# A change to a kernel

A Trainium2 kernel in raw Bass. Each change is traced through the code before it is run; then its result is given, and at the end why.

## The inputs

From the reference program:

~~~python
kernel_name = 'mk_xattn_seq_d2_seqx_r4_2b42ea'
~~~

The reference program's inputs, by name, type and shape:

~~~text
x: float32 [16, 256, 512]
ctx_2048: float32 [16, 256, 512]
mask_BxS2_bf1: bool [16, 256]
L0_xattn_ln1_w: float32 [512]
L0_xattn_ln1_b: float32 [512]
L0_xattn_ln2_w: float32 [512]
L0_xattn_ln2_b: float32 [512]
L0_xattn_maa_x: float32 [512]
L0_xattn_maa_w1: float32 [512, 160]
L0_xattn_maa_w2: float32 [5, 32, 512]
L0_xattn_maa_stack: float32 [5, 512]
L0_xattn_time_decay: float32 [512]
L0_xattn_decay_w1: float32 [512, 64]
L0_xattn_decay_w2: float32 [64, 512]
L0_xattn_faaaa: float32 [32, 16]
L0_xattn_Wr: float32 [512, 512]
L0_xattn_Wk: float32 [512, 512]
L0_xattn_Wv: float32 [512, 512]
L0_xattn_Wg: float32 [512, 512]
L0_xattn_Wo: float32 [512, 512]
L0_xattn_gn_w: float32 [512]
L0_xattn_gn_b: float32 [512]
L0_xattn_ffn_maa_k: float32 [512]
L0_xattn_ffn_maa_r: float32 [512]
L0_xattn_ffn_Wk: float32 [512, 512]
L0_xattn_ffn_Wr: float32 [512, 512]
L0_xattn_ffn_Wv: float32 [512, 512]
L1_xattn_ln1_w: float32 [512]
L1_xattn_ln1_b: float32 [512]
L1_xattn_q_w: float32 [512, 512]
L1_xattn_q_b: float32 [512]
L1_xattn_k_w: float32 [512, 512]
L1_xattn_k_b: float32 [512]
L1_xattn_v_w: float32 [512, 512]
L1_xattn_v_b: float32 [512]
L1_xattn_cproj_w: float32 [512, 512]
L1_xattn_cproj_b: float32 [512]
L1_xattn_ln2_w: float32 [512]
L1_xattn_ln2_b: float32 [512]
L1_xattn_fc_w: float32 [512, 2048]
L1_xattn_fc_b: float32 [2048]
L1_xattn_proj_w: float32 [2048, 512]
L1_xattn_proj_b: float32 [512]
~~~

## The kernel

This version passes the check below. Parts that the changes do not touch are left out, as marked.

~~~python
from contextlib import ExitStack
import concourse.bass as bass
from concourse import mybir
F32 = mybir.dt.float32
F32R = mybir.dt.float32r
U8 = mybir.dt.uint8
ALU = mybir.AluOpType
ACT = mybir.ActivationFunctionType
B, T, E = 16, 256, 512
EC = E // 128
TJ = T // 128
S = 16
MAA, NG, DEC = 32, 5, 64
# ... lines 14 to 22 left out
VB = ["ln1_w", "ln1_b", "q_b", "k_b"]
# ... lines 24 to 29 left out
        self.sem, self.names, self.per = sem, names, len(names)
    def count(self, b, name):
        return b * self.per + self.names.index(name) + 1
def later(b):
    return not isinstance(b, int) or b > 0
def build(nc, x, prev1, prev2, s0, ctxt, mask, vec_a, w_a, maa1, maa2, maa2b, dec1, dec2,
          vec_b, vec_m, w_b, fc_b, rows_b, ident, blocks, sel_in, sel_out, scratch, scratch2, out):
    ctx = ExitStack()
    with ctx:
        def sem(name):
            return ctx.enter_context(nc.semaphore(name))
# ... lines 41 to 45 left out
        idn = sb(ctx, "idn", [128, 128])
        vb = sb(ctx, "vb", [128, len(VB), EC])
        small = sb(ctx, "small", [128, 24])
        banks = [ctx.enter_context(nc.psum_tensor(f"bank{i}", [128, 512], F32)) for i in range(8)]
# ... lines 50 to 118 left out
        halves = ["a", "b"]
        cs = range(EC)
        X_PE = steps("X_PE", ["turn_a", "turn_b", "hid"] + [f"mix{g}{h}" for g in range(NG) for h in halves])
        X_ACT = steps("X_ACT", [f"xn{c}" for c in cs] + ["h1", "h2"])
        X_DVE = steps("X_DVE", ["stat", "mean", "norm", "prev", "shift"] + [f"xx{c}" for c in cs]
                      + [f"mix{g}{c}" for g in range(NG) for c in cs])
        X_POOL = steps("X_POOL", ["eps", "rstd"] + [f"x5{g}{h}" for g in range(NG) for h in halves])
        P_PE = steps("P_PE", ["dh"] + [f"{n}{c}" for c in cs for n in ("zk", "vr")])
        P_ACT = steps("P_ACT", ["dh"] + [f"{n}{c}" for c in cs for n in ("ez", "w", "k", "v", "vhi", "r")])
        P_DVE = steps("P_DVE", [f"vlo{c}" for c in cs])
# ... lines 129 to 134 left out
        elements = [(c, e) for c in cs for e in range(NE)]
# ... lines 136 to 142 left out
        S_POOL = steps("S_POOL", [n for c in cs for q in qs for n in (f"s0{c}{q}", f"rs{c}{q}")])
        S_ACT = steps("S_ACT", [n for c in cs for n in (f"att{c}", f"sq{c}")])
        N_PE = steps("N_PE", [f"var{h}" for h in halves])
        N_ACT = steps("N_ACT", [f"sd{h}" for h in halves])
        N_DVE = steps("N_DVE", [f"{n}{c}" for c in cs for n in ("rstd", "norm", "affine", "gate")])
        K_PE = steps("K_PE", ["wo0", "wo1", "turn_a", "turn_b"] + [f"fk{h}" for h in halves]
                     + ["fr0", "fr1", "fv0", "fv1"])
        K_ACT = steps("K_ACT", [f"xn{c}" for c in cs] + [f"{n}{h}" for h in halves for n in ("relu", "kk")]
                      + ["th0", "th1"])
        K_DVE = steps("K_DVE", ["x10", "x11", "stat", "mean", "norm", "prev", "shift", "xk", "xr"]
# ... lines 153 to 176 left out
        def x_pe1(pe, b):
            pe.wait_ge(X_DVE.sem, X_DVE.count(b, "norm"))
            for h in range(2):
# ... lines 180 to 185 left out
                for c in (2 * h, 2 * h + 1):
                    for j in range(TJ):
                        o = (c % 2) * T + j * 128
                        last = pe.transpose(XB[h][:, o:o + 128], x_t[:, j, c * 128:(c + 1) * 128], idn[:, :])
                last.then_inc(X_PE.sem, 1)
        def x_pe_hid(pe, b):
            pe.wait_ge(X_DVE.sem, X_DVE.count(b, "xx3"))
            pe.wait_ge(X_ACT.sem, X_ACT.count(b, "xn1"))
            for m, (o, n) in enumerate(((0, 128), (T, MAA))):
                for c in cs:
# ... lines 196 to 198 left out
        def x_pe2(pe, b, g):
            if g == 0:
                pe.wait_ge(X_ACT.sem, X_ACT.count(b, "h2"))
            for h in range(2):
                if g:
                    pe.wait_ge(X_DVE.sem, X_DVE.count(b, f"mix{g - 1}{2 * h + 1}"))
                for c in (2 * h, 2 * h + 1):
                    wt = m2[MAA * g:MAA * (g + 1), c * 128:(c + 1) * 128] if g < 4 else m2b[:, c * 128:(c + 1) * 128]
                    hid = h1[MAA * g:MAA * (g + 1), :] if g < 4 else h2[:, :]
                    last = pe.matmul(XB[h][:, (c % 2) * T:(c % 2 + 1) * T], wt, hid, start=True, stop=True)
                last.then_inc(X_PE.sem, 1)
        def x_act1(act, b):
# ... lines 211 to 214 left out
            for c in cs:
# ... lines 216 to 218 left out
        def x_act_hid(act, b):
            if later(b):
                act.wait_ge(X_PE.sem, X_PE.count(b - 1, f"mix{NG - 1}b"))
            act.wait_ge(X_PE.sem, X_PE.count(b, "hid"))
# ... lines 223 to 252 left out
        def x_dve_xx(dve, b):
# ... lines 254 to 256 left out
            for c in cs:
                dve.scalar_tensor_tensor(xx[:, c, :], sx[:, c, :], vcol("maa_x", c), xn[:, c, 1:T + 1],
                                         ALU.mult, ALU.add).then_inc(X_DVE.sem, 1)
        def x_dve2(dve, b, g):
# ... lines 261 to 266 left out
            for c in cs:
                if c % 2 == 0:
                    dve.wait_ge(X_PE.sem, X_PE.count(b, f"mix{g}{halves[c // 2]}"))
# ... lines 270 to 272 left out
        def x_pool1(pool, b):
            if later(b):
                pool.wait_ge(X_DVE.sem, X_DVE.count(b - 1, "norm"))
# ... lines 276 to 287 left out
        def project(pe, bank, half, wt, g, c):
            for i in cs:
# ... lines 290 to 292 left out
        def p_pe(pe, b, c):
            if c == 0:
# ... lines 295 to 297 left out
                for i in cs:
# ... lines 299 to 367 left out
        def g_act(act, b, h, u):
# ... lines 369 to 375 left out
            act.wait_ge(G_PE.sem, G_PE.count(b, f"g{halves[h]}"))
            act.activation(th[:, :, :], PB[h][:, :].rearrange("p (c t) -> p c t", c=2), ACT.Tanh, scale=0.5)\
               .then_inc(G_ACT.sem, 1)
        def g_dve(dve, b, h):
            if later(b):
                dve.wait_ge(N_DVE.sem, N_DVE.count(b - 1, f"gate{2 * h + 1}"))
            dve.wait_ge(G_ACT.sem, G_ACT.count(b, f"th{halves[h]}"))
# ... lines 383 to 495 left out
        def s_act(act, b, c, e):
            if e < BONUS:
                return
            if c == 0:
                if later(b):
                    act.wait_ge(K_PE.sem, K_PE.count(b - 1, "wo1"))
                if later(b):
                    act.wait_ge(N_DVE.sem, N_DVE.count(b - 1, f"norm{EC - 1}"))
# ... lines 504 to 520 left out
        def n_act(act, b, h):
            act.wait_ge(N_PE.sem, N_PE.count(b, f"var{halves[h]}"))
            act.activation(sq[:, 2 * h:2 * h + 2, :], KB[:, :].rearrange("p (c t) -> p c t", c=2), ACT.Sqrt,
                           bias=small[:, 0:1]).then_inc(N_ACT.sem, 1)
        def n_dve(dve, b, c):
            dve.wait_ge(N_ACT.sem, N_ACT.count(b, f"sd{halves[c // 2]}"))
# ... lines 527 to 529 left out
            dve.wait_ge(N_DVE.sem, N_DVE.count(b, f"norm{c}"))
# ... lines 531 to 547 left out
        def k_pe2(pe, b, h):
            if h:
                pe.wait_ge(K_ACT.sem, K_ACT.count(b, "xn1"))
            else:
                pe.wait_ge(K_DVE.sem, K_DVE.count(b, "norm"))
            for c in (2 * h, 2 * h + 1):
                for j in range(TJ):
                    o = (c % 2) * T + j * 128
                    last = pe.transpose(KB[:, o:o + 128], xl[:, j, c * 128:(c + 1) * 128], idn[:, :])
            last.then_inc(K_PE.sem, 1)
        def k_pe_fk(pe, b, h, u):
# ... lines 559 to 565 left out
            for i in cs:
# ... lines 567 to 593 left out
        def k_act1(act, b, h):
# ... lines 595 to 597 left out
            act.wait_ge(K_PE.sem, K_PE.count(b, f"turn_{halves[h]}"))
# ... lines 599 to 601 left out
        def k_act_fk(act, b, h, u):
# ... lines 603 to 608 left out
            act.wait_ge(K_PE.sem, K_PE.count(b, f"fk{halves[h]}"))
            act.activation(kh, KB[:, :].rearrange("p (c t) -> p c t", c=2), ACT.Relu).then_inc(K_ACT.sem, 1)
            act.wait_ge(K_ACT.sem, K_ACT.count(b, f"relu{halves[h]}"))
# ... lines 612 to 646 left out
        def k_dve_xk(dve, b):
# ... lines 648 to 650 left out
            for c in cs:
# ... lines 652 to 654 left out
        def k_dve_xr(dve, b):
# ... lines 656 to 658 left out
            for c in cs:
# ... lines 660 to 672 left out
        def k_pool(pool, b):
            if later(b):
                pool.wait_ge(K_DVE.sem, K_DVE.count(b - 1, "norm"))
# ... lines 676 to 698 left out
        def round_a(eng, p, i, lag):
            def do(name, ahead, *more):
                b = i + ahead
                if name in p and (not isinstance(b, int) or 0 <= b < B):
                    p[name](eng, b, *more)
# ... lines 704 to 706 left out
            for slot in range(-1, len(elements) + lag):
                if 0 <= slot < len(elements):
                    do("S", 0, *elements[slot])
                for name, ahead, *more in SLOTS.get(slot - lag, ()):
                    do(name, ahead, *more)
            for name, ahead, *more in TAIL:
                do(name, ahead, *more)
        def phase_a(eng, p, lag=0):
            def do(name, b, *more):
                if name in p:
                    p[name](eng, b, *more)
            for b in range(2):
# ... lines 719 to 722 left out
                if b:
                    do("proj_in", 0)
                    for c in cs:
# ... lines 726 to 746 left out
            for name, *more in (("wo", 0), ("wo", 1), ("k_stat",), ("k_norm",), ("k_turn", 0), ("k_turn", 1), ("k_shift",), ("k_xk",), ("k_xr",),
                                ("fk", 0), ("fk", 1), ("fr", 0), ("fr", 1), ("fv", 0), ("fv", 1), ("save",)):
                if name in ("wo", "fk", "fr", "fv"):
                    do(name, B - 1, *more, 0)
                    do(name, B - 1, *more, 1)
                    continue
                do(name, B - 1, *more)
        a_done = [X_PE, X_ACT, X_DVE, X_POOL, P_PE, P_ACT, P_DVE, G_PE, G_ACT, G_DVE, S_PE, S_DVE, S_POOL,
                  S_ACT, N_PE, N_ACT, N_DVE, K_PE, K_ACT, K_DVE, K_POOL]
        def end_a(eng):
            for s in a_done:
                eng.wait_ge(s.sem, B * s.per)
            eng.wait_ge(saved, 16 * B)
        ca.close()
        cb = ctx.enter_context(ExitStack())
        WQH = sb(cb, "WQH", [128, 4, EC, E], F32R)
        WQL = sb(cb, "WQL", [128, 4, EC, E], F32R)
        rows = sb(cb, "rows", [128, 2, E])
        mhalf_b = sb(cb, "mhalf_b", [128, TJ])
        h_in = sb(cb, "h_in", [128, TJ, E])
        cx = sb(cb, "cx", [128, EC, T])
        cxh = sb(cb, "cxh", [128, EC, T], F32R)
        cxl = sb(cb, "cxl", [128, EC, T], F32R)
        mk8 = sb(cb, "mk8", [128, T], U8)
        mneg = sb(cb, "mneg", [128, T])
        bstat = sb(cb, "bstat", [128, TJ, 6])
        bmv = sb(cb, "bmv", [128, TJ, 2])
        bve = sb(cb, "bve", [128, TJ])
        brstd = sb(cb, "brstd", [128, TJ])
        hn = sb(cb, "hn", [128, EC, T])
        hnl = sb(cb, "hnl", [128, EC, T], F32R)
        hnh = sb(cb, "hnh", [128, EC, T], F32R)
        qt = sb(cb, "qt", [128, EC, T])
        kt = sb(cb, "kt", [128, EC, T])
        vt = sb(cb, "vt", [128, TJ, E])
        NSC = 4
        sc = sb(cb, "sc", [128, NSC, TJ, T])
        pt = sb(cb, "pt", [128, 2, 2, T])
        mx = sb(cb, "mx", [128, 2, TJ])
        nmx = sb(cb, "nmx", [128, 2, TJ])
        den = sb(cb, "den", [128, 2, TJ])
        rden = sb(cb, "rden", [128, 2, TJ])
        aot = sb(cb, "aot", [128, EC, T])
        aol = sb(cb, "aol", [128, EC, T], F32R)
        aoh = sb(cb, "aoh", [128, EC, T], F32R)
        hb = sb(cb, "hb", [128, TJ, E])
        b_in1 = sem("b_in1")
        m_in = sem("m_in")
        q_in = sem("q_in")
        hc_in = sem("hc_in")
        hb_in = sem("hb_in")
        hid_out = sem("hid_out")
        b_const = sem("b_const")
        split_hi = sem("split_hi")
        split_lo = sem("split_lo")
        hs = range(AH)
        L_PE = steps("L_PE", ["turn_a", "turn_b", "k_a", "q_a", "k_b", "q_b"])
        L_ACT = steps("L_ACT", ["cxh"] + [f"{n}{c}" for c in cs for n in ("hn", "hnh")]
                      + ["k0", "k1", "q0", "q1", "k2", "k3", "q2", "q3"])
        L_DVE = steps("L_DVE", ["stat", "mean", "norm", "cxl", "hnl", "mask"])
        V_PE = steps("V_PE", ["v1", "v0"])
        V_DVE = steps("V_DVE", ["v1", "v0"])
        L_POOL = steps("L_POOL", ["eps", "rstd"])
        TURN, OUT = 3, 4
        A_SLOTS = range(AH + OUT)
        A_PE = steps("A_PE", [n for h in A_SLOTS for n in ([f"s{h}"] if h < AH else [])
                              + ([f"t{h - TURN}"] if 0 <= h - TURN < AH else []) + ([f"o{h - OUT}"] if h >= OUT else [])])
        A_ACT = steps("A_ACT", [n for h in A_SLOTS for n in ([f"p{h - TURN}"] if 0 <= h - TURN < AH else [])
                                + ([f"e{h}"] if h < AH else [])])
        A_DVE = steps("A_DVE", [n for h in A_SLOTS for n in ([f"m{h}", f"n{h}"] if h < AH else [])
                                + ([f"r{h - 1}", f"w{h - 1}"] if 1 <= h <= AH else [])])
        C_PE = steps("C_PE", ["c0", "c1"])
        C_DVE = steps("C_DVE", ["aol_a", "aol_b", "hid0", "hid1"])
        C_ACT = steps("C_ACT", [f"{n}_{h}" for h in halves for n in ("aot", "aoh")])
        C_POOL = steps("C_POOL", ["hb"])
        LB, SB, TBK, OB, CB = banks[0:2], banks[2:4], banks[4], banks[5:7], banks[7]
        def bcol(name, c):
            return vb[:, VB.index(name), c:c + 1]
        def thirds(pe, dst, high, low, moving_high, moving_low, start, stop):
            pe.matmul(dst, high, moving_high, start=start, stop=False)
            pe.matmul(dst, high, moving_low, start=False, stop=False)
            return pe.matmul(dst, low, moving_high, start=False, stop=stop)
        def sp_hc(sp, b):
            if later(b):
                sp.wait_ge(L_DVE.sem, L_DVE.count(b - 1, "mask"))
# ... lines 832 to 847 stand in the diff
                pe.wait_ge(L_DVE.sem, L_DVE.count(b, ("hnl", "cxl")[slot]))
            elif c == 2:
                pe.wait_ge(L_ACT.sem, L_ACT.count(b, f"{'qk'[slot]}1"))
            for i in cs:
                wc = slice(c * 128, (c + 1) * 128)
                last = thirds(pe, LB[slot][:, (c % 2) * T:(c % 2 + 1) * T], WQH[:, slot, i, wc], WQL[:, slot, i, wc],
                              (hnh, cxh)[slot][:, i, :], (hnl, cxl)[slot][:, i, :], i == 0, i == EC - 1)
            if c % 2:
                last.then_inc(L_PE.sem, 1)
        def l_pe_v(pe, b, j, half):
            if half == 0:
                pe.wait_ge(L_ACT.sem, L_ACT.count(b, f"{'qk'[j]}3"))
            for c in (2 * half, 2 * half + 1):
                tok = slice(j * 128, (j + 1) * 128)
                last = thirds(pe, LB[j][:, :], cxh[:, c, tok], cxl[:, c, tok], WQH[:, 2, c, :], WQL[:, 2, c, :],
                              c == 0, c == EC - 1)
            if half:
                last.then_inc(V_PE.sem, 1)
        def l_act(act, b):
            act.wait_ge(hc_in, 48 * b + 48)
# ... lines 868 to 880 stand in the diff
        def l_act_qk(act, b, slot, h):
            if later(b):
                act.wait_ge(A_PE.sem, A_PE.count(b - 1, f"s{8 * h + 7}"))
            act.wait_ge(L_PE.sem, L_PE.count(b, f"{'qk'[slot]}_{halves[h]}"))
            for n in (2 * h, 2 * h + 1):
                act.activation((qt, kt)[slot][:, n, :], LB[slot][:, (n % 2) * T:(n % 2 + 1) * T], ACT.Identity,
                               bias=bcol(("q_b", "k_b")[slot], n)).then_inc(L_ACT.sem, 1)
        def l_dve(dve, b):
            dve.wait_ge(hc_in, 48 * b + 48)
            if later(b):
                dve.wait_ge(L_DVE.sem, L_DVE.count(b - 1, "mean"))
            for j in range(TJ):
                last = dve.bn_stats(bstat[:, j, :], h_in[:, j, :])
            last.then_inc(L_DVE.sem, 1)
            dve.wait_ge(L_DVE.sem, L_DVE.count(b, "stat"))
            if later(b):
                dve.wait_ge(L_POOL.sem, L_POOL.count(b - 1, "eps"))
            alone(dve, passed)
            for j in range(TJ):
                last = dve.bn_aggr(bmv[:, j, :], bstat[:, j, :])
            last.then_inc(L_DVE.sem, 1)
        def l_dve_norm(dve, b):
            dve.wait_ge(L_DVE.sem, L_DVE.count(b, "mean"))
            dve.wait_ge(L_POOL.sem, L_POOL.count(b, "rstd"))
            for j in range(TJ):
                last = dve.tensor_scalar(h_in[:, j, :], h_in[:, j, :], bmv[:, j, 0:1], brstd[:, j:j + 1],
                                         ALU.subtract, ALU.mult)
            last.then_inc(L_DVE.sem, 1)
        def l_dve_low_cx(dve, b):
            if later(b):
                dve.wait_ge(V_PE.sem, V_PE.count(b - 1, "v0"))
            dve.wait_ge(L_ACT.sem, L_ACT.count(b, "cxh"))
            dve.tensor_tensor(cxl[:, :, :], cx[:, :, :], cxh[:, :, :].bitcast(F32), ALU.subtract)\
               .then_inc(L_DVE.sem, 1)
        def l_dve_low(dve, b):
            if later(b):
                dve.wait_ge(L_PE.sem, L_PE.count(b - 1, "q_b"))
            dve.wait_ge(L_ACT.sem, L_ACT.count(b, "hnh3"))
            dve.tensor_tensor(hnl[:, :, :], hn[:, :, :], hnh[:, :, :].bitcast(F32), ALU.subtract)\
               .then_inc(L_DVE.sem, 1)
        def l_dve_mask(dve, b):
            if later(b):
                dve.wait_ge(A_DVE.sem, A_DVE.count(b - 1, f"m{AH - 1}"))
            dve.tensor_scalar(mneg[:, :], mk8[:, :], 0.0, MASKED, ALU.is_equal, ALU.mult).then_inc(L_DVE.sem, 1)
        def l_dve_v(dve, b, j, half):
            if half == 0:
                return
            if j == 1:
                if later(b):
                    dve.wait_ge(A_PE.sem, A_PE.count(b - 1, f"o{AH - 1}"))
            dve.wait_ge(V_PE.sem, V_PE.count(b, f"v{j}"))
            dve.tensor_tensor(vt[:, j, :], LB[j][:, :], rows[:, 0, :], ALU.add).then_inc(V_DVE.sem, 1)
        def l_pool(pool, b):
            if later(b):
                pool.wait_ge(L_DVE.sem, L_DVE.count(b - 1, "norm"))
            pool.wait_ge(L_DVE.sem, L_DVE.count(b, "mean"))
            alone(pool, passed)
            pool.tensor_scalar(bve[:, :], bmv[:, :, 1], 1.0, EPS, ALU.mult, ALU.add).then_inc(L_POOL.sem, 1)
            pool.wait_ge(L_POOL.sem, L_POOL.count(b, "eps"))
            pool.tensor_tensor(brstd[:, :], bve[:, :], mhalf_b[:, :], ALU.pow).then_inc(L_POOL.sem, 1)
        def head(h):
            return h // 4, 32 * (h % 4)
        def a_pe(pe, b, h):
            if h == 0:
                pe.wait_ge(L_ACT.sem, L_ACT.count(b, "q1"))
            if h == AH // 2:
                pe.wait_ge(L_ACT.sem, L_ACT.count(b, "q1"))
            if h == AH // 2:
                pe.wait_ge(L_ACT.sem, L_ACT.count(b, f"q{EC - 1}"))
            if h < AH:
                c, p = head(h)
                if h >= 2:
                    pe.wait_ge(A_DVE.sem, A_DVE.count(b, f"m{h - 2}"))
                else:
                    if later(b):
                        pe.wait_ge(A_DVE.sem, A_DVE.count(b - 1, f"m{AH - 2 + h}"))
                for j in range(TJ):
                    last = pe.matmul(SB[h % 2][:, j * T:(j + 1) * T], qt[p:p + HD, c, j * 128:(j + 1) * 128],
                                     kt[p:p + HD, c, :], start=True, stop=True)
                last.then_inc(A_PE.sem, 1)
            if 0 <= h - TURN < AH:
# ... lines 962 to 968 left out
                for i in range(2):
                    for j in range(TJ):
                        o = i * T + j * 128
                        last = pe.transpose(TBK[:, o:o + 128], sc[:, n % NSC, j, i * 128:(i + 1) * 128], idn[:, :])
                last.then_inc(A_PE.sem, 1)
            if h >= OUT:
# ... lines 975 to 977 left out
                if n == 0:
                    pe.wait_ge(V_DVE.sem, V_DVE.count(b, "v0"))
                if n % (AH // 2) == 0:
                    if later(b):
                        pe.wait_ge(C_ACT.sem, C_ACT.count(b - 1, f"aoh_{halves[c // 2]}"))
# ... lines 983 to 986 left out
        def a_dve(dve, b, h):
            if h < AH:
                dve.wait_ge(A_PE.sem, A_PE.count(b, f"s{h}"))
                if h >= NSC:
                    dve.wait_ge(A_ACT.sem, A_ACT.count(b, f"e{h - NSC}"))
                else:
                    if later(b):
                        dve.wait_ge(A_ACT.sem, A_ACT.count(b - 1, f"e{AH - 1}"))
                if h == 0:
                    dve.wait_ge(L_DVE.sem, L_DVE.count(b, "mask"))
                alone(dve, passed)
                for j in range(TJ):
                    last = dve.tensor_tensor_reduce(out=sc[:, h % NSC, j, :], in0=SB[h % 2][:, j * T:(j + 1) * T],
                                                    in1=mneg[:, :], scale=1.0, scalar=MASKED, op0=ALU.add, op1=ALU.max,
                                                    accum_out=mx[:, h % 2, j:j + 1])
                last.then_inc(A_DVE.sem, 1)
                dve.wait_ge(A_DVE.sem, A_DVE.count(b, f"m{h}"))
                if h >= 2:
                    dve.wait_ge(A_ACT.sem, A_ACT.count(b, f"e{h - 2}"))
                dve.tensor_scalar(nmx[:, h % 2, :], mx[:, h % 2, :], -SCALE, None, ALU.mult).then_inc(A_DVE.sem, 1)
            if 1 <= h <= AH:
                n = h - 1
                dve.wait_ge(A_ACT.sem, A_ACT.count(b, f"e{n}"))
                dve.reciprocal(rden[:, n % 2, :], den[:, n % 2, :]).then_inc(A_DVE.sem, 1)
                dve.wait_ge(A_DVE.sem, A_DVE.count(b, f"r{n}"))
                for j in range(TJ):
                    last = dve.tensor_scalar(sc[:, n % NSC, j, :], sc[:, n % NSC, j, :], rden[:, n % 2, j:j + 1], None,
                                             ALU.mult)
                last.then_inc(A_DVE.sem, 1)
        def a_act(act, b, h):
            if 0 <= h - TURN < AH:
                n = h - TURN
                act.wait_ge(A_PE.sem, A_PE.count(b, f"t{n}"))
                act.activation(pt[:, n % 2], TBK[:, :].rearrange("p (i t) -> p i t", i=2), ACT.Copy).then_inc(A_ACT.sem, 1)
            if h < AH:
                act.wait_ge(A_DVE.sem, A_DVE.count(b, f"n{h}"))
                for j in range(TJ):
                    last = act.activation(sc[:, h % NSC, j, :], sc[:, h % NSC, j, :], ACT.Exp, bias=nmx[:, h % 2, j:j + 1],
                                          scale=SCALE, accum_out=den[:, h % 2, j:j + 1])
                last.then_inc(A_ACT.sem, 1)
        def sp_hb(sp, b):
            if later(b):
                sp.wait_ge(hid_out, 16 * b)
            sp.dma_start(hb[:, :, :], scratch[b].rearrange("(j p) e -> p j e", p=128)).then_inc(hb_in, 16)
        def sp_hid(sp, b):
            sp.wait_ge(C_DVE.sem, C_DVE.count(b, "hid1"))
            sp.dma_start(scratch2[b].rearrange("(j p) e -> p j e", p=128), hb[:, :, :]).then_inc(hid_out, 16)
        def c_pe_out(pe, b, j, half):
            if half == 0:
                if j:
                    pe.wait_ge(C_DVE.sem, C_DVE.count(b, "hid0"))
                else:
                    pe.wait_ge(C_DVE.sem, C_DVE.count(b, "aol_b"))
            for c in (2 * half, 2 * half + 1):
                tok = slice(j * 128, (j + 1) * 128)
                last = thirds(pe, CB[:, :], aoh[:, c, tok], aol[:, c, tok], WQH[:, 3, c, :], WQL[:, 3, c, :],
                              c == 0, c == EC - 1)
            if half:
                last.then_inc(C_PE.sem, 1)
        def c_dve_low(dve, b, h):
            if later(b):
                dve.wait_ge(C_PE.sem, C_PE.count(b - 1, "c1"))
            dve.wait_ge(C_ACT.sem, C_ACT.count(b, f"aoh_{halves[h]}"))
            half = slice(2 * h, 2 * h + 2)
            dve.tensor_tensor(aol[:, half, :], aot[:, half, :], aoh[:, half, :].bitcast(F32), ALU.subtract)\
               .then_inc(C_DVE.sem, 1)
        def c_dve_hid(dve, b, j, half):
            if half == 0:
                return
            if j == 0:
                dve.wait_ge(C_POOL.sem, C_POOL.count(b, "hb"))
            dve.wait_ge(C_PE.sem, C_PE.count(b, f"c{j}"))
            dve.tensor_tensor(hb[:, j, :], CB[:, :], hb[:, j, :], ALU.add).then_inc(C_DVE.sem, 1)
        def c_act(act, b, h):
            if later(b):
                act.wait_ge(C_DVE.sem, C_DVE.count(b - 1, "aol_b"))
            if later(b):
                act.wait_ge(C_PE.sem, C_PE.count(b - 1, "c1"))
            act.wait_ge(A_PE.sem, A_PE.count(b, f"o{AH // 2 * (h + 1) - 1}"))
            for dst in (aot[:, 2 * h:2 * h + 2, :], aoh[:, 2 * h:2 * h + 2, :]):
                act.activation(dst, OB[h][:, :].rearrange("p (c t) -> p c t", c=2), ACT.Copy).then_inc(C_ACT.sem, 1)
        def c_pool(pool, b):
            pool.wait_ge(hb_in, 16 * b + 16)
# ... lines 1070 to 1082 stand in the diff
                b = i + ahead
                if name in p and (not isinstance(b, int) or 0 <= b < B):
                    p[name](eng, b, *more)
            do("hc", 1)
            do("hb", -1)
            for slot in range(AH + OUT + lag):
                if slot < AH + OUT:
                    do("A", 0, slot)
                for name, ahead, *more in B_SLOTS.get(slot - lag, ()):
                    do(name, ahead, *more)
        def phase_b(eng, p, lag=0):
            def do(name, b, *more):
                if name in p:
# ... lines 1096 to 1102 stand in the diff
            for name in ("split", "need"):
                do(name, 1)
            round_b(eng, p, 0, lag)
            round_b(eng, p, 1, lag)
            with eng.Fori(2, B - 1) as i:
                round_b(eng, p, i, lag)
            round_b(eng, p, B - 1, lag)
            for name, *more in (("hb",), ("C_low", 1), ("C_hb",), ("C_out", 0, 0), ("C_out", 0, 1),
                                ("C_out", 1, 0), ("C_out", 1, 1), ("hid",)):
                do(name, B - 1, *more)
        b_done = [V_PE, V_DVE, L_PE, L_ACT, L_DVE, L_POOL, A_PE, A_ACT, A_DVE, C_PE, C_DVE, C_ACT, C_POOL]
        def end_b(eng):
            for s in b_done:
                eng.wait_ge(s.sem, B * s.per)
            eng.wait_ge(hid_out, 16 * B)
        cb.close()
        cc = ctx.enter_context(ExitStack())
        WMH = sb(cc, "WMH", [128, 8, EC, E], F32R)
        WML = sb(cc, "WML", [128, 8, EC, E], F32R)
        vm = sb(cc, "vm", [128, len(VM), EC])
        fcb = sb(cc, "fcb", [128, FC])
        pbias = sb(cc, "pbias", [128, E])
        mhalf_m = sb(cc, "mhalf_m", [128, TJ])
        hm = sb(cc, "hm", [128, TJ, E])
        mstat = sb(cc, "mstat", [128, TJ, 6])
        mmv = sb(cc, "mmv", [128, TJ, 2])
        mve = sb(cc, "mve", [128, TJ])
        mrstd = sb(cc, "mrstd", [128, TJ])
        y = sb(cc, "y", [128, EC, T])
        yh = sb(cc, "yh", [128, EC, T], F32R)
        yl = sb(cc, "yl", [128, EC, T], F32R)
        RING = 3
        gl = sb(cc, "gl", [128, 2, T])
        glh = sb(cc, "glh", [128, RING, T], F32R)
        gll = sb(cc, "gll", [128, RING, T], F32R)
        hp = sb(cc, "hp", [128, TJ, E])
        RAW_AT = (4, 5, 0, 1, 2, 3, 4, 5)
        c_in = sem("c_in")
        quarter6_in = sem("quarter6_in")
        quarter7_in = sem("quarter7_in")
        m_const = sem("m_const")
        hm_in = sem("hm_in")
        hp_in = sem("hp_in")
        stored = sem("stored")
        msplit_hi = sem("msplit_hi")
        msplit_lo = sem("msplit_lo")
        fs = range(FC)
        M_PE = steps("M_PE", ["turn_a", "turn_b"])
        M_ACT = steps("M_ACT", [f"y{c}" for c in cs])
        M_DVE = steps("M_DVE", ["stat", "mean", "norm"])
        M_POOL = steps("M_POOL", ["eps", "rstd"])
        Y_ACT = steps("Y_ACT", ["high"])
        Y_DVE = steps("Y_DVE", ["low"])
        F_PE = steps("F_PE", [f"f{c}" for c in fs])
        F_ACT = steps("F_ACT", [f"g{c}" for c in fs])
        F_DVE = steps("F_DVE", [f"{n}{c}" for c in fs for n in ("high", "low")])
        O_PE = steps("O_PE", [f"o{c}" for c in fs])
        O_DVE = steps("O_DVE", ["out0", "out1"])
        O_POOL = steps("O_POOL", ["hp"])
        MB, FB, PRB = banks[0:2], banks[2:5], banks[5:7]
        OLAG = 2
        NB = len(FB)
        def sp_hm(sp, b):
            if later(b):
                sp.wait_ge(M_PE.sem, M_PE.count(b - 1, "turn_b"))
            sp.dma_start(hm[:, :, :], scratch2[b].rearrange("(j p) e -> p j e", p=128)).then_inc(hm_in, 16)
        def m_dve_stat(dve, b):
            dve.wait_ge(hm_in, 16 * b + 16)
            if later(b):
                dve.wait_ge(M_DVE.sem, M_DVE.count(b - 1, "mean"))
            for j in range(TJ):
                last = dve.bn_stats(mstat[:, j, :], hm[:, j, :])
            last.then_inc(M_DVE.sem, 1)
            dve.wait_ge(M_DVE.sem, M_DVE.count(b, "stat"))
            if later(b):
                dve.wait_ge(M_POOL.sem, M_POOL.count(b - 1, "eps"))
            alone(dve, passed)
            for j in range(TJ):
                last = dve.bn_aggr(mmv[:, j, :], mstat[:, j, :])
            last.then_inc(M_DVE.sem, 1)
        def m_pool(pool, b):
            if later(b):
                pool.wait_ge(M_DVE.sem, M_DVE.count(b - 1, "norm"))
# ... lines 1186 to 1197 left out
        def m_pe(pe, b):
            pe.wait_ge(M_DVE.sem, M_DVE.count(b, "norm"))
            if later(b):
                pe.wait_ge(M_ACT.sem, M_ACT.count(b - 1, "y3"))
            for h in range(2):
                for c in (2 * h, 2 * h + 1):
                    for j in range(TJ):
                        o = (c % 2) * T + j * 128
                        last = pe.transpose(MB[h][:, o:o + 128], hm[:, j, c * 128:(c + 1) * 128], idn[:, :])
                last.then_inc(M_PE.sem, 1)
        def m_act(act, b):
            if later(b):
                act.wait_ge(Y_DVE.sem, Y_DVE.count(b - 1, "low"))
            for c in cs:
                act.wait_ge(M_PE.sem, M_PE.count(b, f"turn_{halves[c // 2]}"))
# ... lines 1213 to 1222 left out
        def f_pe(pe, b, c):
# ... lines 1224 to 1231 left out
            for i in cs:
# ... lines 1233 to 1302 left out
        def round_c(eng, p, i):
            def do(name, ahead, *more):
                b = i + ahead
                if name in p and (not isinstance(b, int) or 0 <= b < B):
                    p[name](eng, b, *more)
            for c in fs:
                if isinstance(i, int) and i == 0:
                    if c % 2 and c < 12 and "part" in p:
                        p["part"](eng, (c + 3) // 2)
                    if c % 2 == 0 and c >= 4 and "need" in p:
                        p["need"](eng, c // 2)
# ... lines 1314 to 1322 left out
        def phase_c(eng, p):
            for name, n in (("hm", 0), ("part", 0), ("M_stat", 0), ("M_norm", 0), ("part", 1), ("M_turn", 0), ("Y", 0),
                            ("need", 1)):
# ... lines 1326 to 1332 left out
        loads_mix = [(seli32, sel_in), (va[:, :, :], vec_a), (idn[:, :], ident),
# ... lines 1334 to 1370 left out
        def _(sp):
# ... lines 1372 to 1382 left out
            phase_b(sp, {"hc": sp_hc, "hb": sp_hb, "hid": sp_hid})
# ... lines 1384 to 1389 left out
        def _(act):
# ... lines 1391 to 1396 left out
            phase_b(act, {"split": act_split, "L_cx": l_act, "L_turn": l_act_turn, "E_qk": l_act_qk, "A": a_act, "C_ao": c_act})
# ... lines 1398 to 1402 left out
        def _(dve):
# ... lines 1404 to 1416 left out
            phase_b(dve, {"split": dve_split, "L_stat": l_dve, "L_norm": l_dve_norm, "L_cx": l_dve_low_cx, "L_low": l_dve_low, "L_mask": l_dve_mask, "L_v": l_dve_v,
                          "A": a_dve, "C_low": c_dve_low, "C_out": c_dve_hid}, 1)
# ... lines 1419 to 1421 left out
        def _(pool):
# ... lines 1423 to 1429 left out
            phase_b(pool, {"L_stat": l_pool, "C_hb": c_pool})
# ... lines 1431 to 1436 left out
        def _(pe):
# ... lines 1438 to 1443 left out
            phase_b(pe, {"need": pe_split, "L_turn": l_pe, "L_qk": l_pe_qk, "L_v": l_pe_v, "A": a_pe,
                         "C_out": c_pe_out})
            end_b(pe)
            phase_c(pe, {"need": pe_need, "M_turn": m_pe, "F": f_pe, "O": o_pe})
def kernel(**inputs):
# ... lines 1449 to 1464 left out
    arrays = {
# ... lines 1466 to 1480 left out
        "vec_b": cols([l1("ln1_w"), l1("ln1_b"), l1("q_b"), l1("k_b")]),
# ... lines 1482 to 1502 left out
~~~

## The check

Each version is built for the chip and then run in the instruction-level simulator with its race detector on. The run must end, and the outputs must be finite and agree with the reference within bounds. A version can fail by a data race, a semaphore race, a deadlock, NaN or inf, wrong values, a read of memory that it has not written, or a refusal by the build. The simulator fills memory that was never written with NaN and refuses most reads of bytes that still belong to an earlier tile.

## Change 1, to the kernel above

~~~diff
--- before.py
+++ after.py
@@ -832,16 +832,16 @@
             sp.dma_start(h_in[:, :, :], scratch[b].rearrange("(j p) e -> p j e", p=128)).then_inc(hc_in, 16)
             sp.dma_start(cx[:, :, :], ctxt[b].rearrange("(c p) t -> p c t", p=128)).then_inc(hc_in, 16)
             sp.dma_start(mk8[:, :], mask[b].partition_broadcast(128)).then_inc(hc_in, 16)
-        def l_pe(pe, b):
-            pe.wait_ge(L_DVE.sem, L_DVE.count(b, "norm"))
-            if later(b):
-                pe.wait_ge(V_DVE.sem, V_DVE.count(b - 1, "v0"))
-            for h in range(2):
-                for c in (2 * h, 2 * h + 1):
-                    for j in range(TJ):
-                        o = (c % 2) * T + j * 128
-                        last = pe.transpose(LB[h][:, o:o + 128], h_in[:, j, c * 128:(c + 1) * 128], idn[:, :])
-                last.then_inc(L_PE.sem, 1)
+        def l_pe(pe, b, h):
+            if h == 0:
+                pe.wait_ge(L_DVE.sem, L_DVE.count(b, "norm"))
+                if later(b):
+                    pe.wait_ge(V_DVE.sem, V_DVE.count(b - 1, "v0"))
+            for c in (2 * h, 2 * h + 1):
+                for j in range(TJ):
+                    o = (c % 2) * T + j * 128
+                    last = pe.transpose(LB[h][:, o:o + 128], h_in[:, j, c * 128:(c + 1) * 128], idn[:, :])
+            last.then_inc(L_PE.sem, 1)
         def l_pe_qk(pe, b, slot, c):
             if c == 0:
                 pe.wait_ge(L_ACT.sem, L_ACT.count(b, "hnh3"))
@@ -868,13 +868,14 @@
             if later(b):
                 act.wait_ge(V_PE.sem, V_PE.count(b - 1, "v0"))
             act.activation(cxh[:, :, :], cx[:, :, :], ACT.Copy).then_inc(L_ACT.sem, 1)
-        def l_act_turn(act, b):
-            if later(b):
-                act.wait_ge(L_DVE.sem, L_DVE.count(b - 1, "hnl"))
-            if later(b):
-                act.wait_ge(L_PE.sem, L_PE.count(b - 1, "q_b"))
-            for c in cs:
-                act.wait_ge(L_PE.sem, L_PE.count(b, f"turn_{halves[c // 2]}"))
+        def l_act_turn(act, b, h):
+            if h == 0:
+                if later(b):
+                    act.wait_ge(L_DVE.sem, L_DVE.count(b - 1, "hnl"))
+                if later(b):
+                    act.wait_ge(L_PE.sem, L_PE.count(b - 1, "q_b"))
+            act.wait_ge(L_PE.sem, L_PE.count(b, f"turn_{halves[h]}"))
+            for c in (2 * h, 2 * h + 1):
                 for dst in (hn[:, c, :], hnh[:, c, :]):
                     act.activation(dst, LB[c // 2][:, (c % 2) * T:(c % 2 + 1) * T], ACT.Identity,
                                    bias=bcol("ln1_b", c), scale=bcol("ln1_w", c)).then_inc(L_ACT.sem, 1)
@@ -1070,13 +1071,14 @@
             pool.tensor_tensor(hb[:, :, :], hb[:, :, :], rows[:, 1, :].unsqueeze(1).broadcast_to([128, TJ, E]), ALU.add)\
                 .then_inc(C_POOL.sem, 1)
         B_SLOTS = {
-            0: [("L_v", 0, 1, 0), ("L_v", 0, 1, 1), ("C_low", -1, 1), ("C_hb", -1), ("L_stat", 1)], 1: [("L_v", 0, 0, 0)],
-            2: [("L_v", 0, 0, 1)], 3: [("L_norm", 1)], 4: [("C_out", -1, 0, 0), ("L_cx", 1)], 5: [("L_turn", 1)],
-            6: [("C_out", -1, 0, 1), ("L_low", 1)], 8: [("L_qk", 1, 1, 0)], 9: [("L_qk", 1, 1, 1), ("E_qk", 1, 1, 0)],
-            10: [("C_out", -1, 1, 0)], 11: [("C_out", -1, 1, 1), ("hid", -1)],
-            12: [("L_qk", 1, 0, 0)], 13: [("L_qk", 1, 0, 1), ("E_qk", 1, 0, 0)], 14: [("C_ao", 0, 0)], 15: [("C_low", 0, 0)],
-            16: [("L_qk", 1, 1, 2)], 17: [("L_qk", 1, 1, 3), ("E_qk", 1, 1, 1), ("L_mask", 1)],
-            18: [("L_qk", 1, 0, 2)], 19: [("L_qk", 1, 0, 3), ("C_ao", 0, 1), ("E_qk", 1, 0, 1)],
+            0: [("L_v", 0, 1, 0), ("L_v", 0, 1, 1), ("C_low", -1, 1), ("C_hb", -1)], 1: [("L_v", 0, 0, 0)],
+            2: [("L_v", 0, 0, 1)], 3: [("L_stat", 1)], 4: [("C_out", -1, 0, 0), ("L_norm", 1)],
+            5: [("C_out", -1, 0, 1), ("L_cx", 1)], 6: [("C_out", -1, 1, 0)], 7: [("L_turn", 1, 0), ("C_out", -1, 1, 1)],
+            8: [("L_turn", 1, 1), ("hid", -1)], 9: [("L_qk", 1, 1, 0), ("L_low", 1)],
+            10: [("L_qk", 1, 1, 1), ("E_qk", 1, 1, 0)], 11: [("L_qk", 1, 0, 0)], 12: [("L_qk", 1, 0, 1), ("E_qk", 1, 0, 0)],
+            13: [("L_qk", 1, 1, 2), ("C_ao", 0, 0)], 14: [("L_qk", 1, 1, 3), ("C_low", 0, 0)], 15: [("L_qk", 1, 0, 2)],
+            16: [("E_qk", 1, 1, 1), ("L_mask", 1)], 17: [("L_qk", 1, 0, 3)], 18: [("E_qk", 1, 0, 1)],
+            19: [("C_ao", 0, 1)],
         }
         def round_b(eng, p, i, lag):
             def do(name, ahead, *more):
@@ -1096,7 +1098,7 @@
                     p[name](eng, b, *more)
             if "split" in p:
                 p["split"](eng, 0)
-            for name, *more in (("L_stat",), ("L_norm",), ("L_cx",), ("L_turn",), ("L_low",), ("need",), ("L_qk", 1, 0), ("L_qk", 1, 1),
+            for name, *more in (("L_stat",), ("L_norm",), ("L_cx",), ("L_turn", 0), ("L_turn", 1), ("L_low",), ("need",), ("L_qk", 1, 0), ("L_qk", 1, 1),
                                 ("E_qk", 1, 0), ("L_qk", 0, 0), ("L_qk", 0, 1), ("E_qk", 0, 0), ("L_qk", 1, 2),
                                 ("L_qk", 1, 3), ("E_qk", 1, 1), ("L_qk", 0, 2), ("L_qk", 0, 3), ("E_qk", 0, 1), ("L_mask",)):
                 do(name, 0, *more)
~~~

### Trace

1. Diff, in order.
 - `l_pe` gains argument `h`: half `h` of the transposes of `h_in` into `LB[h]` (banks 0, 1); the `norm` and `v0` waits now sit under `h == 0`; one `L_PE` increment per call.
 - `l_act_turn` gains `h`: chunks `2h, 2h+1` of `hn`/`hnh`; the `hnl` and `q_b` waits sit under `h == 0`.
 - `B_SLOTS`: new slots for L_stat, L_norm, L_cx, L_turn, L_low, L_qk, E_qk, L_mask, C_out, hid, C_ao(0), C_low(0).
 - Prologue list: `("L_turn",)` becomes `("L_turn", 0), ("L_turn", 1)`.

2. Call arity. `p[name](eng, b, *more)` now passes `h` in the prologue and in slots 7 and 8. The dictionaries bind "L_turn" only for act (`l_act_turn`) and pe (`l_pe`), both two-argument now. No new tensor or name appears, and the transposes and activations keep their operands.

3. Do increments still arrive in the order that `steps` names? L_PE is `turn_a, turn_b, k_a, q_a, k_b, q_b`. PE issues turn_a in slot 7, turn_b 8, k_a 10 (c=1), q_a 12, k_b 14, q_b 17: same order. The Trainium skill's TensorE page says matmuls start and complete in program order, so count 6b+1 really is turn_a. L_ACT: cxh 5, hn/hnh 0-1 in 7, 2-3 in 8, k0 k1 in 10, q0 q1 in 12, k2 k3 in 16, q2 q3 in 18: as named. L_DVE: stat and mean 3, norm 4, cxl 5, hnl 9, mask 16: as named. C_DVE: aol_a 14, then next round aol_b 0, hid0 5, hid1 7. C_ACT: a in 13, b in 19. L_POOL is eps, rstd within one call. All match.

4. Split waits. With `h == 1`, `l_pe` has no wait before writing `LB[1]`. The last foreign reader of bank 1 is the DVE add for v1, issued before v0. The `h == 0` call already waited `V_DVE.count(b - 1, "v0")` on the same PE queue, which covers v1 as well (names are `["v1", "v0"]`). For ACT, `h == 1` writes `hn[:, 2:4]` and `hnh[:, 2:4]`; the `h == 0` call waited for hnl(b-1), the reader of `hn`, and q_b(b-1), the reader of `hnh`, on the same FIFO queue. The two guards persist. The loop form also holds: `later(b)` is true for a symbolic b.

5. Banks 0 and 1 through a middle round, i=5, b=6. L_v(5) uses LB[1] in slot 0 and LB[0] in 1-2; DVE empties them at indices 1 and 3 (lag 1). Turn_a into LB[0] in slot 7 waits v0(5). ACT reads LB[0] in slot 7 while PE may fill LB[1]: different banks. k c=0 in slot 9 waits `hnh3`, so both banks are evacuated. q c=0 in slot 11 writes LB[0] behind that wait. k c=2 in slot 13 waits `k1`, ACT's slot 10. q c=2 in slot 15 waits `q1`, slot 12. Next round L_v j=1 waits `k3`, j=0 waits `q3`. No bank is shared by reader and writer at once.

6. Does q c=3, now two slots after c=2, disturb the first half by its `start`? Each c runs its four i with start at i=0 and stop at i=3 inside one call. The PSUM page says start clears the bank's bits, not data; c=2's sum is already finished. The same test for CB: j=0 spans slots 4-5 and j=1 slots 6-7, and only those matmuls write bank 7 in between; the transposes of slot 7 go to bank 0.

7. CB reuse. c_pe_out j=1 in slot 6 waits hid0. DVE does hid0 at index 6, after A(6), which needs s6. PE issues A(6) before the slot-6 list, so s6 precedes that wait. hid0 also needs c0, from PE slot 5, and C_POOL hb from slot 0. A(6) on DVE needs e5, whose ACT slot 5 needs n5 and t2 (PE slot 5). No circle closes here.

8. Remaining cross-engine chain for deadlock:
 - DVE index 4: stat, mean need hc_in, loaded at round start after mask(5). POOL rstd follows mean; DVE norm at index 5 needs rstd.
 - PE slot 7 needs norm (index 5). DVE up to index 5 needs PE slots up to 5 only.
 - DVE index 6 cxl needs ACT cxh in slot 5, which needs v0 on PE slot 2.
 - PE slot 9 needs hnh3 (ACT slot 8) and cxl (index 6). ACT slot 8 needs turn_b and t5 (PE slot 8) and n8 (index 8, s8).
 - DVE index 10 hnl needs hnh3; A(10) there needs s10 and e9. PE slot 11 needs hnl.
 - ACT 10, 12, 16, 18 need PE 10, 12, 14, 17.
 - DVE index 8 does hid1 from c1, PE slot 7; SP's hid then runs.
 Each wait points to something issued earlier in slot order.

9. Is `qt`/`kt` overwritten early, E_qk having moved? `l_act_qk` waits `s{8h+7}` of round b-1. E_qk(k,0) in slot 10 needs s7 of this round, PE slot 7. E_qk(k,1) in slot 16, earlier than before, needs s15, PE slot 15. Heads 0-7 read chunks 0-1 and heads 8-15 chunks 2-3 (`head`), so those waits guard the right halves. a_pe of the next round waits q1 and q3, which lie after the matching k steps.

10. L_low moved after k's first matmuls. Which operand does k use? Slot index 1 picks `cxh, cxl` and waits `cxl`; q picks `hnh, hnl` and waits `hnl`. q at slot 11 is therefore guarded. Writing hnl waits q_b(b-1). The writes of cxh and cxl wait v0(b-1), the last PE reader.

11. h_in refill. sp_hc(b) waits mask(b-1); mask follows hnl on DVE, hnl waited hnh3, and hnh3 came after turn_b, the last read of `h_in`. cx is read for cxh and cxl, both before mask. mk8 is read by mask itself. mneg is rewritten at index 17 after the wait on m15 (DVE index 15).

12. Output side. C_ao(0,0) in slot 13 waits o7 (PE slot 11), and C_PE c1(b-1), now slot 7, so `aoh` is free. aol_a in slot 14 also waits c1(b-1). C_ao(0,1) waits o15, PE slot 19, issued in that slot before ACT needs it; OB reuse waits aoh. hb: SP's hid waits hid1, and the next hb load waits hid_out.

13. Ends. Round 0 drops ahead -1 entries by `0 <= b`, round 15 drops ahead 1, and the tail finishes C for B-1 in unchanged form. Keys stop at 19, and DVE's loop of 21 trips reaches slot 19. Prologue turns a, b run before L_low on PE and ACT. The body of `alone` is left out; its call sites keep their place inside unchanged functions.

14. No fault stands. The riskiest new access is turn_b's write to `LB[1]` without a wait of its own; it is closed by `pe.wait_ge(V_DVE.sem, V_DVE.count(b - 1, "v0"))` in the `h == 0` call ahead on the same queue. The forecast is that the version passes, with the unseen `alone` as the residual doubt.

Verdict before the run: it passes the check (chance of passing: 92 in 100).

### Result

The version passed the check.

## Why change 1 passed

A near version failed with a data race:

~~~text
RaceCondition: Single-core race (core 0)
WRITE(h_in) without proper synchronization with prior op READ(h_in) which is PE instruction #5933, but this WRITE is only synchronized with PE instructions through #5918.
Prior Instruction I-10676 :  PE Matmult wait:S[V_DVE]>=2 out=[dt.float32@bank0_set:[[512, 128], [1, 128]]] in=[dt.float32@idn_set:[[128, 128], [1, 128]], dt.float32@h_in_set:[[1024, 128], [1, 128]]] start_tensor_calc=True stop_tensor_calc=True is_transpose=True tile_size=(128, 128) tile_position=(0, 0) 
[cut]
~~~

From that version to this one:

~~~diff
--- before.py
+++ after.py
@@ -1073,6 +1073,6 @@
         B_SLOTS = {
             0: [("L_v", 0, 1, 0), ("L_v", 0, 1, 1), ("C_low", -1, 1), ("C_hb", -1)], 1: [("L_v", 0, 0, 0)],
-            2: [("L_v", 0, 0, 1)], 3: [("L_stat", 1)], 4: [("C_out", -1, 0, 0), ("L_cx", 1)],
-            5: [("C_out", -1, 0, 1), ("L_norm", 1)], 6: [("C_out", -1, 1, 0)], 7: [("L_turn", 1, 0), ("C_out", -1, 1, 1)],
+            2: [("L_v", 0, 0, 1)], 3: [("L_stat", 1)], 4: [("C_out", -1, 0, 0), ("L_norm", 1)],
+            5: [("C_out", -1, 0, 1), ("L_cx", 1)], 6: [("C_out", -1, 1, 0)], 7: [("L_turn", 1, 0), ("C_out", -1, 1, 1)],
             8: [("L_turn", 1, 1), ("hid", -1)], 9: [("L_qk", 1, 1, 0), ("L_low", 1)],
             10: [("L_qk", 1, 1, 1), ("E_qk", 1, 1, 0)], 11: [("L_qk", 1, 0, 0)], 12: [("L_qk", 1, 0, 1), ("E_qk", 1, 0, 0)],
~~~

The order of increments on `L_DVE` could most easily have broken. `steps("L_DVE", ["stat", "mean", "norm", "cxl", "hnl", "mask"])` turns a name into a position, so the rule, from the code, is that DVE must issue them in that order. For b=1, `count(b, "norm")` is 6+3=9. This version puts `("L_norm", 1)` in slot 4 and `("L_cx", 1)` in slot 5. DVE thus raises the semaphore by norm to 9 and by cxl to 10, and `pe.wait_ge(L_DVE.sem, L_DVE.count(b, "norm"))` in `l_pe` means what it says.

The near version swaps the two. There cxl raises the count to 9, and PE may transpose `h_in` while `l_dve_norm` still has to rewrite it in place. The message names the read: a PE transpose of `h_in` into bank0, waiting `V_DVE` >= 2, which is `count(0, "v0")`, so half a of b=1. The writer is cut. It is likely norm of b=1, because the refill in `sp_hc` waits for mask, which follows hnl, hnh3 and turn_b. The kernel before the change also had norm ahead of cxl, in slots 3 and 4.

The trace in hindsight. The forecast was right. Step 3 decided it: it lists "norm 4, cxl 5" against the names of `L_DVE`, the order that the near version breaks. Steps 4, 5 and 11 close the split waits, the banks and the refill of `h_in`; their slots and counts recount correctly. Step 14 ranks turn_b's write to `LB[1]` as the riskiest access, while the near run failed on the order checked in step 3. Step 13 leaves the body of `alone` unread, and step 14 keeps it as a doubt; the pass settles that doubt for the simulator. No chip run is shown.

To carry over. When a schedule table is reordered and waits turn a step's name into a position in a list, check on each engine that the new issue order of the incrementing instructions equals that list.
